# First attention layer: softmax-denominator partial sums moved from a GpSimd/VectorE split to VectorE alone, with one shared semaphore

A Trainium2 kernel in raw Bass, reviewed for correctness before it was run.

## The reference

~~~python
import numpy as np
import jax
import jax.numpy as jnp
def _softmax(x, axis=-1):
    return jax.nn.softmax(x, axis=axis)
def _gelu(x):
    return jax.nn.gelu(x, approximate=True)
def _silu(x):
    return jax.nn.silu(x)
def _sigmoid(x):
    return jax.nn.sigmoid(x)
def _layernorm(x, axis=-1, eps=1e-05):
    m = jnp.mean(x, axis=axis, keepdims=True)
    v = jnp.var(x, axis=axis, keepdims=True)
    return (x - m) / jnp.sqrt(v + eps)
def _scatter_add(tgt, idx, src, axis=0):
    return tgt.at[idx].add(src)
def _segment_sum(src, seg, n):
    return jax.ops.segment_sum(src, seg, n)
kernel_name = 'mk_xattn_ffn_d2_seqx_r4_fa2ed1'
def setup_inputs(seed: int=0):
    np.random.seed(seed)
    _w = jnp.asarray
    def _rec_inputs():
        import jax
        import jax.numpy as jnp
        _rk = jax.random.key(seed)
        x = -0.0005146 + 1 * jax.random.normal(jax.random.fold_in(_rk, 1), (4, 1024, 256), jnp.float32)
        _lenS = 1024 - jax.random.randint(jax.random.fold_in(_rk, 7), (4,), 0, max(1, 1024 // 4) + 1, jnp.int32)
        _lenS2 = 77 - jax.random.randint(jax.random.fold_in(_rk, 8), (4,), 0, max(1, 77 // 4) + 1, jnp.int32)
        _ctx_768P = jax.random.normal(jax.random.fold_in(_rk, 11), (4, 16, 192), jnp.float32)
        _ctx_768c = jax.random.dirichlet(jax.random.fold_in(_rk, 511), 0.3 * jnp.ones((16,), jnp.float32), (4, 77))
        _ctx_768t = jnp.einsum('bsk,bkd->bsd', _ctx_768c, _ctx_768P)
        _ctx_768t = _ctx_768t * jax.lax.rsqrt(jnp.mean(jnp.square(_ctx_768t)) + 1e-12) * 0.953939
        ctx_768 = -0.00040386 + 0.999972 * (_ctx_768t + 0.3 * jax.random.normal(jax.random.fold_in(_rk, 611), (4, 77, 192), jnp.float32))
        _validS = jnp.arange(1024)[None, :] < _lenS[:, None]
        _validS2 = jnp.arange(77)[None, :] < _lenS2[:, None]
        _causal = jnp.tril(jnp.ones((1024, 1024), dtype=bool))
        mask_BxS2_bk0 = jnp.logical_not(jnp.broadcast_to(_validS2[:, :], (4, 77)))
        mask_BxS2_bf1 = jnp.ones((4, 77), dtype=bool)
        return (x, ctx_768, mask_BxS2_bk0, mask_BxS2_bf1)
    x, ctx_768, mask_BxS2_bk0, mask_BxS2_bf1 = _rec_inputs()
    def _L0_xattn_setup():
        import jax, jax.numpy as jnp
        import numpy as np
        DIM_IN, DIM_LAT, DIM_HEAD = (192, 256, 64)
        INNER = max(DIM_LAT, DIM_IN)
        HEADS = INNER // DIM_HEAD
        SCALE = DIM_HEAD ** (-0.5)
        RMS_EPS = 1e-08
        LN_EPS = 1e-05
        def layernorm(x, g, b):
            mu = jnp.mean(x, axis=-1, keepdims=True)
            var = jnp.mean((x - mu) ** 2, axis=-1, keepdims=True)
            return (x - mu) * jax.lax.rsqrt(var + LN_EPS) * g + b
        def rmsnorm(x, gamma):
            norm = jnp.sqrt(jnp.sum(x * x, axis=-1, keepdims=True)) * x.shape[-1] ** (-0.5)
            return x / jnp.maximum(norm, RMS_EPS) * gamma
        key = jax.random.key(seed)
        ks = jax.random.split(key, 12)
        b, n, m = (4, 1024, 128)
        x = jax.random.normal(ks[0], (b, n, DIM_IN), jnp.float32)
        latents = jax.random.normal(ks[1], (b, m, DIM_LAT), jnp.float32)
        mask = jax.random.randint(ks[2], (b, n), 0, 2).astype(bool)
        s = lambda k, sh, fan: jax.random.normal(k, sh, jnp.float32) * fan ** (-0.5)
        return {'x': x, 'latents': latents, 'mask': mask, 'ln_x_g': jnp.ones((DIM_IN,), jnp.float32), 'ln_x_b': jnp.zeros((DIM_IN,), jnp.float32), 'ln_l_g': jnp.ones((DIM_LAT,), jnp.float32), 'ln_l_b': jnp.zeros((DIM_LAT,), jnp.float32), 'qn_g': jnp.ones((DIM_HEAD,), jnp.float32), 'kn_g': jnp.ones((DIM_HEAD,), jnp.float32), 'Wq': s(ks[3], (INNER, DIM_LAT), DIM_LAT), 'Wkv': s(ks[4], (2 * INNER, DIM_IN), DIM_IN), 'Wlkv': s(ks[5], (2 * INNER, DIM_LAT), DIM_LAT), 'Wo': s(ks[6], (DIM_LAT, INNER), INNER), 'bo': jnp.zeros((DIM_LAT,), jnp.float32)}
    _L0_xattn_all = _L0_xattn_setup()
    _L0_xattn_in = {k: v for k, v in _L0_xattn_all.items() if k in ('ln_x_g', 'ln_x_b', 'ln_l_g', 'ln_l_b', 'qn_g', 'kn_g', 'Wq', 'Wkv', 'Wlkv', 'Wo', 'bo')}
    del _L0_xattn_all
    def _L0_ffn_setup():
        import jax, jax.numpy as jnp
        import numpy as np
        B, N, C, F, E, K = (2, 512, 256, 1024, 8, 2)
        key = jax.random.key(seed)
        k = jax.random.split(key, 6)
        xavier1 = float(np.sqrt(6.0 / (C + F)))
        xavier2 = float(np.sqrt(6.0 / (F + C)))
        return {'x': jax.random.normal(k[0], (B, N, C), dtype=jnp.float32), 'router_w': jax.random.normal(k[1], (E, C), dtype=jnp.float32) * 0.01, 'w1': jax.random.uniform(k[2], (E, F, C), dtype=jnp.float32, minval=-xavier1, maxval=xavier1), 'b1': jnp.zeros((E, F), dtype=jnp.float32), 'w2': jax.random.uniform(k[3], (E, C, F), dtype=jnp.float32, minval=-xavier2, maxval=xavier2), 'b2': jnp.zeros((E, C), dtype=jnp.float32)}
    _L0_ffn_all = _L0_ffn_setup()
    _L0_ffn_in = {k: v for k, v in _L0_ffn_all.items() if k in ('router_w', 'w1', 'b1', 'w2', 'b2')}
    del _L0_ffn_all
    def _L1_xattn_setup():
        import jax, jax.numpy as jnp
        import numpy as np
        DIM = 256
        CTX_DIM = 192
        HEADS = 16
        key = jax.random.key(seed)
        ks = jax.random.split(key, 7)
        B, N, M = (4, 1024, 64)
        x = jax.random.normal(ks[0], (B, N, DIM), dtype=jnp.float32)
        context = jax.random.normal(ks[1], (B, M, CTX_DIM), dtype=jnp.float32)
        context_mask = jnp.ones((B, M), dtype=bool)
        s_d = 1.0 / np.sqrt(DIM)
        s_c = 1.0 / np.sqrt(CTX_DIM)
        Wq = jax.random.normal(ks[2], (DIM, DIM), dtype=jnp.float32) * s_d
        Wk = jax.random.normal(ks[3], (CTX_DIM, DIM), dtype=jnp.float32) * s_c
        Wv = jax.random.normal(ks[4], (CTX_DIM, DIM), dtype=jnp.float32) * s_c
        Wo = jax.random.normal(ks[5], (DIM, DIM), dtype=jnp.float32) * s_d
        return {'x': x, 'context': context, 'context_mask': context_mask, 'Wq': Wq, 'Wk': Wk, 'Wv': Wv, 'Wo': Wo}
    _L1_xattn_all = _L1_xattn_setup()
    _L1_xattn_in = {k: v for k, v in _L1_xattn_all.items() if k in ('Wq', 'Wk', 'Wv', 'Wo')}
    del _L1_xattn_all
    def _L1_ffn_setup():
        import jax, jax.numpy as jnp
        import numpy as np
        B, S, D, H, E, TOP_K = (4, 512, 256, 512, 8, 2)
        key = jax.random.key(seed)
        ks = jax.random.split(key, 5)
        scale_d = 1.0 / np.sqrt(D)
        scale_h = 1.0 / np.sqrt(H)
        return {'x': jax.random.normal(ks[0], (B, S, D), dtype=jnp.float32), 'gate_w': jax.random.normal(ks[1], (D, E), dtype=jnp.float32) * scale_d, 'w1': jax.random.normal(ks[2], (E, D, H), dtype=jnp.float32) * scale_d, 'w2': jax.random.normal(ks[3], (E, D, H), dtype=jnp.float32) * scale_d, 'w3': jax.random.normal(ks[4], (E, H, D), dtype=jnp.float32) * scale_h}
    _L1_ffn_all = _L1_ffn_setup()
    _L1_ffn_in = {k: v for k, v in _L1_ffn_all.items() if k in ('gate_w', 'w1', 'w2', 'w3')}
    del _L1_ffn_all
    return {'x': x, 'ctx_768': ctx_768, 'mask_BxS2_bk0': mask_BxS2_bk0, 'mask_BxS2_bf1': mask_BxS2_bf1, 'L0_xattn_ln_x_g': _L0_xattn_in['ln_x_g'], 'L0_xattn_ln_x_b': _L0_xattn_in['ln_x_b'], 'L0_xattn_ln_l_g': _L0_xattn_in['ln_l_g'], 'L0_xattn_ln_l_b': _L0_xattn_in['ln_l_b'], 'L0_xattn_qn_g': _L0_xattn_in['qn_g'], 'L0_xattn_kn_g': _L0_xattn_in['kn_g'], 'L0_xattn_Wq': _L0_xattn_in['Wq'], 'L0_xattn_Wkv': _L0_xattn_in['Wkv'], 'L0_xattn_Wlkv': _L0_xattn_in['Wlkv'], 'L0_xattn_Wo': _L0_xattn_in['Wo'], 'L0_xattn_bo': _L0_xattn_in['bo'], 'L0_ffn_router_w': _L0_ffn_in['router_w'], 'L0_ffn_w1': _L0_ffn_in['w1'], 'L0_ffn_b1': _L0_ffn_in['b1'], 'L0_ffn_w2': _L0_ffn_in['w2'], 'L0_ffn_b2': _L0_ffn_in['b2'], 'L1_xattn_Wq': _L1_xattn_in['Wq'], 'L1_xattn_Wk': _L1_xattn_in['Wk'], 'L1_xattn_Wv': _L1_xattn_in['Wv'], 'L1_xattn_Wo': _L1_xattn_in['Wo'], 'L1_ffn_gate_w': _L1_ffn_in['gate_w'], 'L1_ffn_w1': _L1_ffn_in['w1'], 'L1_ffn_w2': _L1_ffn_in['w2'], 'L1_ffn_w3': _L1_ffn_in['w3']}
def reference(x, ctx_768, mask_BxS2_bk0, mask_BxS2_bf1, L0_xattn_ln_x_g, L0_xattn_ln_x_b, L0_xattn_ln_l_g, L0_xattn_ln_l_b, L0_xattn_qn_g, L0_xattn_kn_g, L0_xattn_Wq, L0_xattn_Wkv, L0_xattn_Wlkv, L0_xattn_Wo, L0_xattn_bo, L0_ffn_router_w, L0_ffn_w1, L0_ffn_b1, L0_ffn_w2, L0_ffn_b2, L1_xattn_Wq, L1_xattn_Wk, L1_xattn_Wv, L1_xattn_Wo, L1_ffn_gate_w, L1_ffn_w1, L1_ffn_w2, L1_ffn_w3):
    import jax
    import jax.numpy as jnp
    def _L0_xattn_ref(x, latents, mask, ln_x_g, ln_x_b, ln_l_g, ln_l_b, qn_g, kn_g, Wq, Wkv, Wlkv, Wo, bo):
        import jax, jax.numpy as jnp
        import numpy as np
        DIM_IN, DIM_LAT, DIM_HEAD = (192, 256, 64)
        INNER = max(DIM_LAT, DIM_IN)
        HEADS = INNER // DIM_HEAD
        SCALE = DIM_HEAD ** (-0.5)
        RMS_EPS = 1e-08
        LN_EPS = 1e-05
        def layernorm(x, g, b):
            mu = jnp.mean(x, axis=-1, keepdims=True)
            var = jnp.mean((x - mu) ** 2, axis=-1, keepdims=True)
            return (x - mu) * jax.lax.rsqrt(var + LN_EPS) * g + b
        def rmsnorm(x, gamma):
            norm = jnp.sqrt(jnp.sum(x * x, axis=-1, keepdims=True)) * x.shape[-1] ** (-0.5)
            return x / jnp.maximum(norm, RMS_EPS) * gamma
        b, n, _ = x.shape
        m = latents.shape[1]
        xn = layernorm(x, ln_x_g, ln_x_b)
        ln = layernorm(latents, ln_l_g, ln_l_b)
        q = ln @ Wq.T
        kv = jnp.concatenate([xn @ Wkv.T, ln @ Wlkv.T], axis=1)
        k, v = (kv[..., :INNER], kv[..., INNER:])
        split_heads = lambda t: t.reshape(t.shape[0], t.shape[1], HEADS, DIM_HEAD).transpose(0, 2, 1, 3)
        q, k, v = (split_heads(q), split_heads(k), split_heads(v))
        qn = rmsnorm(q, qn_g) * SCALE
        kn = rmsnorm(k, kn_g)
        attn = jnp.einsum('bhid,bhjd->bhij', qn, kn)
        full_mask = jnp.pad(mask, ((0, 0), (0, m)), constant_values=True)
        attn = jnp.where(full_mask[:, None, None, :], attn, -jnp.finfo(attn.dtype).max)
        attn = jax.nn.softmax(attn, axis=-1)
        out = jnp.einsum('bhij,bhjd->bhid', attn, v)
        out = out.transpose(0, 2, 1, 3).reshape(b, m, INNER)
        return out @ Wo.T + bo
    def _L0_ffn_ref(x, router_w, w1, b1, w2, b2):
        import jax, jax.numpy as jnp
        import numpy as np
        B, N, C, F, E, K = (2, 512, 256, 1024, 8, 2)
        Bb, Nn, Cc = x.shape
        x_flat = x.reshape(-1, Cc)
        logits = jnp.einsum('tc,ec->te', x_flat, router_w)
        probs = jax.nn.softmax(logits, axis=-1)
        top_w, top_idx = jax.lax.top_k(probs, K)
        top_w = top_w / (jnp.sum(top_w, axis=-1, keepdims=True) + 1e-09)
        h = jnp.einsum('tc,efc->tef', x_flat, w1) + b1[None]
        h = jax.nn.relu(h)
        y = jnp.einsum('tef,ecf->tec', h, w2) + b2[None]
        sel = jnp.take_along_axis(y, top_idx[:, :, None], axis=1)
        out = jnp.einsum('tkc,tk->tc', sel, top_w)
        return out.reshape(Bb, Nn, Cc)
    def _L1_xattn_ref(x, context, context_mask, Wq, Wk, Wv, Wo):
        import jax, jax.numpy as jnp
        import numpy as np
        DIM = 256
        CTX_DIM = 192
        HEADS = 16
        B, N, _ = x.shape
        M = context.shape[1]
        hd = DIM // HEADS
        scale = hd ** (-0.5)
        q = (x @ Wq).reshape(B, N, HEADS, hd).transpose(0, 2, 1, 3)
        k = (context @ Wk).reshape(B, M, HEADS, hd).transpose(0, 2, 1, 3)
        v = (context @ Wv).reshape(B, M, HEADS, hd).transpose(0, 2, 1, 3)
        scores = jnp.einsum('bhid,bhjd->bhij', q, k) * scale
        max_neg = -jnp.finfo(scores.dtype).max
        scores = jnp.where(context_mask[:, None, None, :], scores, max_neg)
        attn = jax.nn.softmax(scores, axis=-1)
        out = jnp.einsum('bhij,bhjd->bhid', attn, v)
        out = out.transpose(0, 2, 1, 3).reshape(B, N, DIM)
        return out @ Wo
    def _L1_ffn_ref(x, gate_w, w1, w2, w3):
        import jax, jax.numpy as jnp
        import numpy as np
        B, S, D, H, E, TOP_K = (4, 512, 256, 512, 8, 2)
        gate_scores = jax.nn.softmax(x @ gate_w, axis=-1)
        top_vals, top_idx = jax.lax.top_k(gate_scores, TOP_K)
        mask = (jax.nn.one_hot(top_idx, E, dtype=x.dtype) * top_vals[..., None]).sum(axis=-2)
        weights = mask / (mask.sum(axis=-1, keepdims=True) + 1e-09)
        g = jax.nn.silu(jnp.einsum('bsd,edh->bseh', x, w1)) * jnp.einsum('bsd,edh->bseh', x, w2)
        expert_out = jnp.einsum('bseh,ehd->bsed', g, w3)
        return jnp.einsum('bse,bsed->bsd', weights, expert_out)
    x = x + _L0_xattn_ref(ctx_768, _layernorm(x, axis=-1), mask_BxS2_bk0, L0_xattn_ln_x_g, L0_xattn_ln_x_b, L0_xattn_ln_l_g, L0_xattn_ln_l_b, L0_xattn_qn_g, L0_xattn_kn_g, L0_xattn_Wq, L0_xattn_Wkv, L0_xattn_Wlkv, L0_xattn_Wo, L0_xattn_bo)
    x = x + _L0_ffn_ref(_layernorm(x, axis=-1), L0_ffn_router_w, L0_ffn_w1, L0_ffn_b1, L0_ffn_w2, L0_ffn_b2)
    x = x + _L1_xattn_ref(_layernorm(x, axis=-1), ctx_768, mask_BxS2_bf1, L1_xattn_Wq, L1_xattn_Wk, L1_xattn_Wv, L1_xattn_Wo)
    x = x + _L1_ffn_ref(_layernorm(x, axis=-1), L1_ffn_gate_w, L1_ffn_w1, L1_ffn_w2, L1_ffn_w3)
    return x
_drawn_inputs = setup_inputs
def setup_inputs(seed=0):
    import zlib
    import numpy as np
    out = dict(_drawn_inputs(seed))
    spreads = {'L0_xattn_ln_x_g': (1.0, 0.6),
     'L0_xattn_ln_x_b': (0.0, 0.348),
     'L0_xattn_ln_l_g': (1.0, 0.2),
     'L0_xattn_ln_l_b': (0.0, 0.1),
     'L0_xattn_qn_g': (1.0, 0.2),
     'L0_xattn_kn_g': (1.0, 0.2),
     'L0_xattn_bo': (0.0, 0.1),
     'L0_ffn_b1': (0.0, 0.1),
     'L0_ffn_b2': (0.0, 0.1)}
    factors = {}
    for name, (base, spread) in spreads.items():
        noise = np.random.default_rng([zlib.crc32(name.encode()), seed]).standard_normal(out[name].shape)
        drawn = base * np.exp(spread * noise) if base else spread * noise
        out[name] = jnp.asarray(drawn.astype(out[name].dtype))
    for name, factor in factors.items():
        out[name] = (out[name] * factor).astype(out[name].dtype)
    return out
~~~

## The kernel before

This version passed the check below.

Parts that the change does not touch are left out, as marked.

~~~python
from contextlib import ExitStack
import concourse.bass as bass
from concourse import mybir
F32 = mybir.dt.float32
F16 = mybir.dt.float16
I32 = mybir.dt.int32
U32 = mybir.dt.uint32
U8 = mybir.dt.uint8
ALU = mybir.AluOpType
ACT = mybir.ActivationFunctionType
AX = mybir.AxisListType
P = 128
B = 4
S = 1024
T = B * S // P
TB = S // P
D = 256
DC = 192
M = 77
MP = 80
LN_EPS = 1e-5
RMS_EPS = 1e-8
MASKED = -1e30
# ... lines 24 to 27 left out
E = 8
F0, F1 = 1024, 512
WS = 64.0
class Names:
    pass
class Mem:
    def __init__(self, nc, stack):
        self.nc, self.stack, self.own = nc, stack, []
    def sb(self, name, shape, dt=F32):
        return self.stack.enter_context(self.nc.sbuf_tensor(name, shape, dt))
    def ps(self, name, shape, dt=F32):
        return self.stack.enter_context(self.nc.psum_tensor(name, shape, dt))
    def sem(self, name):
        handle = self.nc.alloc_semaphore(name=name)
# ... lines 42 to 74 left out
def attention0_inputs(nc, g, a):
    with ExitStack() as st:
# ... lines 77 to 179 left out
        def _(dve):
# ... lines 181 to 201 left out
            dve.wait_ge(v_step, 14)
            dve.tensor_scalar(ss[:], ss[:], 1.0 / HD0, RMS_EPS ** 2, ALU.mult, ALU.max).then_inc(v_step, 1)
            token_rows(T // 2, T)
            dve.wait_ge(x_step, T)
# ... lines 206 to 213 left out
            dve.scalar_tensor_tensor(g.gain[:], gq[:], SCALE0, gk[:], ALU.mult, ALU.mult).then_inc(v_step, 1)
            dve.wait_ge(v_step, 17)
            dve.tensor_reduce(gabs[:], g.gain[:], AX.X, ALU.max, apply_absolute_value=True).then_inc(v_step, 1)
            dve.wait_ge(v_step, 18)
            dve.tensor_scalar(g.shift[:, B:B + 1], gabs[:], -float(HD0), None, ALU.mult).then_inc(v_step, 1)
            dve.tensor_scalar(g.shift[0:M, 0:B], mask[:], 1.0, -MASKED, ALU.subtract, ALU.mult).then_inc(v_step, 1)
            dve.wait_ge(v_step, 20)
            dve.tensor_scalar(g.shift[0:M, 0:B], g.shift[0:M, 0:B], g.shift[0:M, B:B + 1], None,
                              ALU.add).then_inc(v_step, 1)
            dve.wait_ge(hi_done, 1)
            dve.tensor_tensor(khl[:, :, 1, :], kn[:], khl[:, :, 0, :], ALU.subtract).then_inc(v_step, 1)
            dve.wait_ge(v_step, 22)
        @block.tensor
        def _(pe):
            pe.wait_ge(ld_ctx, 16)
            pe.wait_ge(g.consts, 4)
            def turn(src, k0):
                for b in range(B):
                    pe.transpose(tr[:, k0, b * M:(b + 1) * M], src[:, b, 0:P], g.ident[0:M, 0:M])
                    last = pe.transpose(tr[0:DC - P, k0 + 1, b * M:(b + 1) * M], src[:, b, P:DC],
                                        g.ident[0:M, 0:M])
                last.then_inc(t_done, 1)
            turn(ctx, 0)
            pe.wait_ge(v_step, 13)
            turn(zc, 2)
            pe.wait_ge(ev, 4)
            pe.wait_ge(ld_w, 32)
            for b in range(B):
                pe.matmul(kv[:, b, :], lnT[:, 0, b, :], wkv[:, 0, :], start=True, stop=False)
                last = pe.matmul(kv[:, b, :], lnT[0:DC - P, 1, b, :], wkv[0:DC - P, 1, :], start=False, stop=True)
            last.then_inc(kv_done, 1)
            pe.wait_ge(hi_done, 1)
            pe.wait_ge(v_step, 22)
            t16 = tr[:].bitcast(F16)
            for n in range(2):
                for h in range(B * H0):
                    last = pe.transpose(t16[:, 2 * n + h // 8, (h % 8) * MP:(h % 8) * MP + M],
                                        khl[:, h, n:n + 2, :].rearrange("p o d -> p (o d)"), g.ident16[0:M, 0:M])
            last.then_inc(kt_done, 1)
def summarise(dve, g, tmp, ve, twice):
    seen = g.stat_seen
    g.stat_seen += 7
    stats, steps = g.stats, g.stat_steps
    dve.tensor_tensor(tmp[:, 0, :], stats[:, :, 1], stats[:, :, 4], ALU.add).then_inc(steps, 1)
    dve.tensor_tensor(tmp[:, 1, :], stats[:, :, 1], stats[:, :, 4], ALU.subtract).then_inc(steps, 1)
    dve.tensor_tensor(tmp[:, 2, :], stats[:, :, 2], stats[:, :, 5], ALU.add).then_inc(steps, 1)
    dve.wait_ge(steps, seen + 3)
    dve.tensor_scalar(g.mean[:], tmp[:, 0, :], 0.5, None, ALU.mult).then_inc(steps, 1)
    dve.tensor_tensor(tmp[:, 3, :], tmp[:, 1, :], tmp[:, 1, :], ALU.mult).then_inc(steps, 1)
    dve.wait_ge(steps, seen + 5)
    dve.scalar_tensor_tensor(tmp[:, 0, :], tmp[:, 3, :], D / 4, tmp[:, 2, :], ALU.mult, ALU.add).then_inc(steps, 1)
    dve.wait_ge(steps, seen + 6)
    grow, eps = (1.0 + LN_EPS, LN_EPS ** 2) if twice else (1.0, LN_EPS)
    dve.tensor_scalar(ve[:], tmp[:, 0, :], grow / D, eps, ALU.mult, ALU.add).then_inc(steps, 1)
def attention0(nc, g):
    HALF = S // 2
    KT = TB + 1
    UNITS = 4
    STEPS = UNITS * KT
    with ExitStack() as st:
        m = Mem(nc, st)
        z = m.sb("z0", [P, 2, D])
        lnT = m.sb("lnT0", [P, 2, 2, P])
        w, gl, bl, bo, wo = g.wqkv, g.gl, g.bl, g.bo, g.wo
        sq = m.sb("sq0", [P, 2, 2 * D])
        ss = m.sb("ss0", [P, 2, 2 * H0])
        rn = m.sb("rn0", [P, 2, 2 * H0])
        qk = m.sb("qk0", [P, 2, 2 * H0, HD0])
        hl = m.sb("hl0", [P, 2, 2 * H0, 3, HD0], F16)
        qT = m.sb("qT", [P, H0, S], F16)
        kT = m.sb("kT", [P, 2, H0, S], F16)
        v = m.sb("v0", [P, KT, D])
        pr = m.sb("probs", [P, 4, 2, HALF])
        acc = m.sb("acc", [P, 2, 2, HALF])
        oT = m.sb("oT0", [P, 2, HALF])
        rden = m.sb("rden", [P, HALF])
        cshift = m.sb("cshift", [M, 1])
        lo = m.ps("lower_banks", [P, 4, 512])
        mid = m.ps("middle_banks", [P, 2, 512])
        hi = m.ps("upper_banks", [P, 2, 512])
        zT = [lo[:, i, 0:2 * P].rearrange("p (k t) -> p k t", k=2) for i in range(2)]
        pqk = [lo[:, 2 + i, :] for i in range(2)]
        pv = [mid[:, i, 0:D] for i in range(2)]
        t3 = hi[:].bitcast(F16).rearrange("p a (h t) -> p a h t", t=P)
        sc = lo[:].rearrange("p (s j) q -> p s j q", s=2)
        po = [mid[:, i, :] for i in range(2)]
        pden = hi[:, 0, :]
        py = hi[:, 1, :].rearrange("p (c d) -> p c d", c=2)
        def y_bank(i):
            return py if i < 3 else pden.rearrange("p (c d) -> p c d", c=2)
        z_done, t1_done, e1_done, mm_done = m.sem("l_z"), m.sem("l_t1"), m.sem("l_e1"), m.sem("l_mm")
        sq_done, v_ev, ss_done, rn_done, qk_done = m.sem("l_sq"), m.sem("l_v"), m.sem("l_ss"), m.sem("l_rn"), m.sem("l_qk")
        hi_done, lo_done, t3_done, e3_act, e3_dve = m.sem("l_hi"), m.sem("l_lo"), m.sem("l_t3"), m.sem("l_e3a"), m.sem("l_e3v")
        n_done, bo_done, vc_done = m.sem("l_n"), m.sem("l_bo"), m.sem("l_vc")
        s_done, e_done, pv_done = m.sem("a_s"), m.sem("a_e"), m.sem("a_pv")
        acc0, acc1, den_done, r_done = m.sem("a_acc0"), m.sem("a_acc1"), m.sem("a_den"), m.sem("a_r")
        o_done, y_done, x_done, st_done = m.sem("a_o"), m.sem("a_y"), m.sem("a_x"), m.sem("a_st")
        recycle(nc, g, m)
        block = st.enter_context(nc.Block())
        @block.sync
        def _(sp):
            sp.wait_ge(g.marked, 2)
            for zs in g.zs:
                for c in range(C):
                    sp.dma_start(zs.rearrange("(n c p) d -> p n c d", p=P, c=C)[:, :, c, :],
                                 g.zeros[:, c:c + 1, :].to_broadcast([P, NT, ROW // 2])).then_inc(g.cleared, 16)
            for spare in g.spare:
                sp.dma_start(spare.rearrange("(c p) d -> p c d", p=P), g.blank[:]).then_inc(g.cleared, 16)
            sp.wait_ge(g.cleared, 96)
        def rows(k):
            return P if k < TB else M
        LAG = 4
        def pipeline(stages):
            for s in range(-1, TB + LAG):
                for stage, lag, start in stages:
                    if start <= s - lag < TB:
                        stage(s - lag)
        def batches(eng, body):
            with eng.Fori(0, B - 1) as b:
                body(b, True)
            body(B - 1, False)
        @block.tensor
        def _(pe):
            def turn_z(first, l):
                t, i = first + l, l % 2
                pe.wait_ge(z_done, t + 1)
                if l >= 2:
                    pe.wait_ge(e1_done, t - 1)
                for k in range(2):
                    last = pe.transpose(zT[i][:, k, :], z[:, i, k * P:(k + 1) * P], g.ident[:])
                last.then_inc(t1_done, 1)
            def project(first, l):
                t, i = first + l, l % 2
                if l >= 2:
                    pe.wait_ge(qk_done, t - 1)
                    pe.wait_ge(v_ev, t - 1)
                    pe.wait_ge(sq_done, t - 1)
                pe.wait_ge(e1_done, t + 1)
                for k in range(2):
                    pe.matmul(pqk[i], lnT[:, i, k, :], w[:, k, 0:2 * D], start=(k == 0), stop=(k == 1))
                for k in range(2):
                    last = pe.matmul(pv[i], lnT[:, i, k, :], w[:, k, 2 * D:], start=(k == 0), stop=(k == 1))
                last.then_inc(mm_done, 1)
            def turn_parts(first, l):
                t, i = first + l, l % 2
                pe.wait_ge(hi_done, t + 1)
                pe.wait_ge(lo_done, t + 1)
                if l >= 1:
                    pe.wait_ge(e3_act, t)
                    pe.wait_ge(e3_dve, t)
                for h in range(H0):
                    pe.transpose(t3[:, 0, h, :], hl[:, i, h, 0:2, :].rearrange("p o d -> p (o d)"), g.ident16[:])
                for form in range(2):
                    for h in range(H0):
                        last = pe.transpose(t3[:, 1, form * H0 + h, :],
                                            hl[:, i, H0 + h, form:form + 2, :].rearrange("p o d -> p (o d)"), g.ident16[:])
                last.then_inc(t3_done, 1)
            def scores(b, n, fresh):
                u, k = divmod(n, KT)
                half, pair = divmod(u, 2)
                if not fresh:
                    pe.wait_ge(e_done, STEPS * b + n - 1)
                for j in range(2):
                    h = 2 * pair + j
                    q = qT[:, h, half * HALF:(half + 1) * HALF]
                    for form in range(2):
                        if k < TB:
                            kk = kT[:, form, h, k * P:(k + 1) * P]
                        else:
                            kk = g.kctx[:, form, bass.ds(b * H0 + h, 1), 0:M]
                            kk = kk.rearrange("p o m -> p (o m)")
                        last = pe.matmul(sc[0:rows(k), n % 2, j, :], kk, q, start=(form == 0), stop=(form == 1))
                last.then_inc(s_done, 1)
            def values(b, n):
                u, k = divmod(n, KT)
                pair = u % 2
                pe.wait_ge(e_done, STEPS * b + n + 1)
                if k == 0 and u >= 2:
                    pe.wait_ge(o_done, UNITS * b + u - 1)
                for j in range(2):
                    h = 2 * pair + j
                    last = pe.matmul(po[u % 2][j * HD0:(j + 1) * HD0, :], v[0:rows(k), k, h * HD0:(h + 1) * HD0],
                                     pr[0:rows(k), n % 4, j, :], start=(k == 0), stop=(k == KT - 1))
                last.then_inc(pv_done, 1)
            def denominators(b, u):
                pe.wait_ge(acc0, TB * (UNITS * b + u + 1))
                pe.wait_ge(acc1, TB * (UNITS * b + u + 1))
                if u > 0:
                    pe.wait_ge(r_done, UNITS * b + u)
                for j in range(2):
                    last = pe.matmul(pden[j * HD0:(j + 1) * HD0, :], g.ones[:, 0:HD0], acc[:, u % 2, j, :],
                                     start=True, stop=True)
                last.then_inc(den_done, 1)
            def output(b, half):
                pe.wait_ge(o_done, UNITS * b + 2 * half + 2)
                for r in range(2):
                    i = 2 * half + r
                    if 0 < i < 3:
                        pe.wait_ge(x_done, UNITS * b + i)
                    for c in range(2):
                        tok = (2 * r + c) * P
                        for pair in range(2):
                            last = pe.matmul(y_bank(i)[:, c, :], oT[:, pair, tok:tok + P], wo[:, pair, :],
                                             start=(pair == 0), stop=(pair == 1))
                    last.then_inc(y_done, 1)
            def body(b, more):
                first = b * TB
                pipeline([(lambda l: turn_z(first, l), 0, 2), (lambda l: project(first, l), 1, 2),
                          (lambda l: turn_parts(first, l), 4, 0)])
                pe.wait_ge(e3_act, first + TB)
                pe.wait_ge(e3_dve, first + TB)
                pe.wait_ge(vc_done, 2 * b + 2)
                scores(b, 0, True)
                for n in range(STEPS):
                    if n % 2 == 0:
                        scores(b, n + 1, n == 0)
                        if n + 2 < STEPS:
                            scores(b, n + 2, False)
                    values(b, n)
                    u, k = divmod(n, KT)
                    if u > 0 and k == 1:
                        denominators(b, u - 1)
                    if u == 2 and k == 6:
                        output(b, 0)
                if more:
                    turn_z(first + TB, 0)
                denominators(b, UNITS - 1)
                if more:
                    turn_z(first + TB, 1)
                    pe.wait_ge(o_done, UNITS * b + UNITS - 1)
                    project(first + TB, 0)
                output(b, 1)
                if more:
                    project(first + TB, 1)
                pe.wait_ge(x_done, UNITS * b + UNITS)
            turn_z(0, 0)
            turn_z(0, 1)
            project(0, 0)
            project(0, 1)
            batches(pe, body)
        @block.scalar
        def _(act):
            def gain_and_shift(first, l):
                t, i = first + l, l % 2
                act.wait_ge(t1_done, t + 1)
                if l >= 2:
                    act.wait_ge(mm_done, t - 1)
                for k in range(2):
                    last = act.activation(lnT[:, i, k, :], zT[i][:, k, :], ACT.Identity, bias=bl[:, k:k + 1],
                                          scale=gl[:, k:k + 1])
                last.then_inc(e1_done, 1)
            def squares(first, l):
                t, i = first + l, l % 2
                act.wait_ge(mm_done, t + 1)
                if l >= 2:
                    act.wait_ge(ss_done, 2 * t - 2)
                act.activation(sq[:, i, :], pqk[i], ACT.Square).then_inc(sq_done, 1)
                act.copy(v[:, l, :], pv[i]).then_inc(v_ev, 1)
            def high(first, l):
                t, i = first + l, l % 2
                act.wait_ge(n_done, t + 1)
                if l >= 2:
                    act.wait_ge(t3_done, t - 1)
                act.copy(hl[:, i, :, 0:3:2, :],
                         qk[:, i].rearrange("p (h o) d -> p h o d", o=1).to_broadcast([P, 2 * H0, 2, HD0])).then_inc(hi_done, 1)
            def keys_out(first, l):
                act.wait_ge(t3_done, first + l + 1)
                act.copy(kT[:, :, :, l * P:(l + 1) * P], t3[:, 1].rearrange("p (f h) t -> p f h t", f=2)
                         ).then_inc(e3_act, 1)
            def head(first):
                gain_and_shift(first, 0)
                gain_and_shift(first, 1)
                squares(first, 0)
                squares(first, 1)
            def body(b, more):
                first = b * TB
                pipeline([(lambda l: high(first, l), 3, 0), (lambda l: gain_and_shift(first, l), 0, 2),
                          (lambda l: squares(first, l), 1, 2), (lambda l: keys_out(first, l), 4, 0)])
                for n in range(STEPS):
                    k = n % KT
                    act.wait_ge(s_done, STEPS * b + n + 1)
                    if n >= 4:
                        u4, k4 = divmod(n - 4, KT)
                        act.wait_ge(pv_done, STEPS * b + n - 3)
                        act.wait_ge(acc0, TB * (UNITS * b + u4) + max(k4, 1))
                        act.wait_ge(acc1, TB * (UNITS * b + u4) + max(k4, 1))
                    r = rows(k)
                    if n == TB:
                        act.wait_ge(vc_done, 2 * b + 2)
                    bias = g.shift[:, B:B + 1] if k < TB else cshift[:]
                    act.activation(pr[0:r, n % 4], sc[0:r, n % 2], ACT.Exp, bias=bias).then_inc(e_done, 1)
                if more:
                    head(first + TB)
            head(0)
            batches(act, body)
        def sum_up(eng, sem, j, b, n):
            u, k = divmod(n, KT)
            if k == 0:
                return
            eng.wait_ge(e_done, STEPS * b + n + 1)
            if k == 1:
                if u >= 2:
                    eng.wait_ge(den_done, UNITS * b + u - 1)
                eng.tensor_tensor(acc[:, u % 2, j, :], pr[:, (n - 1) % 4, j, :], pr[:, n % 4, j, :],
                                  ALU.add).then_inc(sem, 1)
            else:
                eng.wait_ge(sem, TB * (UNITS * b + u) + k - 1)
                r = rows(k)
                eng.tensor_tensor(acc[0:r, u % 2, j, :], acc[0:r, u % 2, j, :], pr[0:r, n % 4, j, :],
                                  ALU.add).then_inc(sem, 1)
        @block.gpsimd
        def _(pool):
            def root(t, i):
                pool.wait_ge(ss_done, 2 * t + 2)
                pool.tensor_tensor(rn[:, i, :], ss[:, i, :], g.neghalf[:, 0:2 * H0], ALU.pow).then_inc(rn_done, 1)
                pool.wait_ge(z_done, t + 1)
                xt = g.x[:, bass.ds(t, 1), :].rearrange("p o d -> p (o d)")
                pool.tensor_tensor(xt, xt, bo[:], ALU.add).then_inc(bo_done, 1)
            with pool.Fori(0, B) as b:
                pool.wait_ge(mm_done, b * TB + 1)
                pool.tensor_copy(cshift[:], g.shift[0:M, bass.ds(b, 1)]).then_inc(vc_done, 1)
                pool.tensor_copy(v[0:M, TB, :], g.vctx[:, bass.ds(b, 1), :].rearrange("p o d -> p (o d)")).then_inc(vc_done, 1)
                with pool.Fori(0, TB // 2) as n:
                    for i in range(2):
                        root(b * TB + 2 * n + i, i)
                for n in range(STEPS):
                    sum_up(pool, acc1, 1, b, n)
        @block.vector
        def _(dve):
            def center(first, l):
                t, i = first + l, l % 2
                if l >= 2:
                    dve.wait_ge(t1_done, t - 1)
                dve.tensor_scalar(z[:, i:i + 1, :], g.x[:, bass.ds(t, 1), :], g.mean[:, bass.ds(t, 1)],
                                  g.rstd[:, bass.ds(t, 1)], ALU.subtract, ALU.mult).then_inc(z_done, 1)
            def sums(first, l):
                t, i = first + l, l % 2
                dve.wait_ge(sq_done, t + 1)
                dve.tensor_reduce(ss[:, i, :], sq[:, i, :].rearrange("p (h d) -> p h d", d=HD0), AX.X,
                                  ALU.add).then_inc(ss_done, 1)
                dve.wait_ge(ss_done, 2 * t + 1)
                dve.tensor_scalar(ss[:, i, :], ss[:, i, :], 1.0 / HD0, RMS_EPS ** 2, ALU.mult, ALU.max).then_inc(ss_done, 1)
            def norm(first, l):
                t, i = first + l, l % 2
                dve.wait_ge(rn_done, t + 1)
                if l >= 2:
                    dve.wait_ge(hi_done, t - 1)
                dve.tensor_tensor(qk[:, i], pqk[i].rearrange("p (h d) -> p h d", d=HD0),
                                  rn[:, i, :].rearrange("p (h o) -> p h o", o=1).to_broadcast([P, 2 * H0, HD0]),
                                  ALU.mult).then_inc(qk_done, 1)
                dve.wait_ge(qk_done, t + 1)
                dve.tensor_tensor(qk[:, i, 0:H0, :], qk[:, i, 0:H0, :],
                                  g.gain[:].rearrange("p (o d) -> p o d", o=1).to_broadcast([P, H0, HD0]),
                                  ALU.mult).then_inc(n_done, 1)
            def low(first, l):
                t, i = first + l, l % 2
                dve.wait_ge(hi_done, t + 1)
                dve.tensor_tensor(hl[:, i, :, 1, :], qk[:, i], hl[:, i, :, 0, :], ALU.subtract).then_inc(lo_done, 1)
            def queries_out(first, l):
                dve.wait_ge(t3_done, first + l + 1)
                dve.tensor_copy(qT[:, :, l * P:(l + 1) * P], t3[:, 0, 0:H0, :]).then_inc(e3_dve, 1)
            def normalise(b, u):
                half, pair = divmod(u, 2)
                dve.wait_ge(den_done, UNITS * b + u + 1)
                dve.reciprocal(rden[:], pden).then_inc(r_done, 1)
                dve.wait_ge(r_done, UNITS * b + u + 1)
                dve.wait_ge(pv_done, STEPS * b + KT * (u + 1))
                dve.tensor_tensor(oT[:, pair, :], po[u % 2], rden[:], ALU.mult).then_inc(o_done, 1)
            def residual(b, half):
                for r in range(2):
                    i = 2 * half + r
                    dve.wait_ge(y_done, UNITS * b + i + 1)
                    xt = g.x[:, bass.ds(b * TB + 2 * i, 2), :]
                    dve.tensor_tensor(xt, xt, y_bank(i), ALU.add).then_inc(x_done, 1)
                    dve.wait_ge(x_done, UNITS * b + i + 1)
                    for c in range(2):
                        t = bass.ds(b * TB + 2 * i + c, 1)
                        dve.bn_stats(g.stats[:, t, :], g.x[:, t, :]).then_inc(st_done, 1)
            def body(b, more):
                first = b * TB
                pipeline([(lambda l: center(first, l), -1, 2), (lambda l: low(first, l), 3, 0),
                          (lambda l: norm(first, l), 2, 0), (lambda l: sums(first, l), 1, 0),
                          (lambda l: queries_out(first, l), 4, 0)])
                for n in range(STEPS):
                    u, k = divmod(n, KT)
                    sum_up(dve, acc0, 0, b, n)
                    if u > 0 and k == 2:
                        normalise(b, u - 1)
                    if u == 2 and k == 7:
                        residual(b, 0)
                if more:
                    center(first + TB, 0)
                    center(first + TB, 1)
                normalise(b, UNITS - 1)
                residual(b, 1)
            center(0, 0)
            center(0, 1)
            batches(dve, body)
            dve.wait_ge(st_done, T)
def hold(eng, g, sem, value):
    eng.wait_ge(sem, value)
    eng.wait_ge(g.consts, 4)
C = 2
NT = (2 * B * S + E * (C * P - 1)) // (C * P)
SLOTS = NT * C * P
PIECE = 1024
ROW = 2 * D + 8
SPARE = C * P
def route(nc, g, layer, gate, first_pieces, last_pieces):
    R = 4
    GROUP = T // (E // 2)
    assert len(first_pieces) == 2
    late = [(src, dst, e) for src, dst in last_pieces for e in range(E)]
    EACH = T // len(late)
    NP = 2 * E
    with ExitStack() as st:
        m = Mem(nc, st)
        nm = g.name
        stat_tmp = m.sb(nm("stat_tmp"), [P, 4, T])
        stat_ve = m.sb(nm("stat_ve"), [P, T])
        z = m.sb(nm("z"), [P, 4, D])
        zr = m.sb(nm("zr"), [P, R, D])
        zrow = m.sb(nm("zrow"), [P, R, ROW // 2])
        zhl = zrow[:].bitcast(F16)
        stage = m.sb(nm("stage"), [P, 4, PIECE])
        zTs = m.sb(nm("zTs"), [P, 2, 2, P])
        gw = m.sb(nm("gw"), [P, 2, E])
        upper = m.sb(nm("upper"), [P, P])
        rev = m.sb(nm("rev"), [P, E])
        tiles = m.sb(nm("tiles"), [P, NT, E])
        lg, l2, oh0, oh1, wk, wk2, ex = (m.sb(nm(f"r{i}"), [P, T, E]) for i in range(7))
        m0, m1, r0, e1, sm, den, pf = (m.sb(nm(f"c{i}"), [P, T]) for i in range(7))
        cnt, cumt, base = (m.sb(nm(f"e{i}"), [P, E]) for i in range(3))
        cnti, cntj = (m.sb(nm(f"ei{i}"), [P, E], I32) for i in range(2))
        pz = [m.ps(nm(f"pz{i}"), [P, 4, P]) for i in range(2)]
        plg = m.ps(nm("plg"), [P, 512])
        prk = m.ps(nm("prk"), [P, 512])
        ptot = m.ps(nm("ptot"), [P, 512])
        ld, z_done, hi_done, lo_done = m.sem(nm("ld")), m.sem(nm("z_")), m.sem(nm("hi")), m.sem(nm("lo"))
        t_done, ev, lg_done, p_step = m.sem(nm("t")), m.sem(nm("ev")), m.sem(nm("lg")), m.sem(nm("p"))
        v_step, ex_done, rk_done = m.sem(nm("v")), m.sem(nm("ex")), m.sem(nm("rk"))
        meta_done = m.sem(nm("meta"))
        w_ld = [m.sem(nm(f"w_ld{i}")) for i in range(4)]
        w_hi, w_lo, zr_done = m.sem(nm("w_hi")), m.sem(nm("w_lo")), m.sem(nm("zr_"))
        summed, roots = g.stat_seen + 7, g.stat_runs
        g.stat_runs += 2
        sc, before = g.moved, g.moved_before
        g.moved_before += 32 * (T // R)
        recycle(nc, g, m)
        block = st.enter_context(nc.Block())
        @block.sync
        def _(sp):
            sp.dma_start(gw[:], gate.rearrange("(k p) e -> p k e", p=P)).then_inc(ld, 16)
            for b in range(B):
                sp.dma_start(g.rows[layer][b * S:(b + 1) * S, :].rearrange("(t p) d -> p t d", p=P),
                             g.x[:, b * TB:(b + 1) * TB, :]).then_inc(g.x_home, 16)
            def fetch(n, early):
                for r in range(4):
                    src = first_pieces[r % 2][0]
                    if not early:
                        sp.wait_ge(w_lo, 4 * n - 4 + r + 1)
                    sp.dma_start(stage[:, r:r + 1, :].rearrange("p o (k n) -> p (o k) n", k=src(0).shape[1]),
                                 src(2 * n + r // 2)).then_inc(w_ld[r], 16)
            fetch(0, True)
            with sp.Fori(1, E // 2) as n:
                fetch(n, False)
            for j, (src, _, e) in enumerate(late):
                r = j % 4
                sp.wait_ge(w_lo, NP + j - 3)
                sp.dma_start(stage[:, r:r + 1, :].rearrange("p o (k n) -> p (o k) n", k=src(0).shape[1]), src(e)
                             ).then_inc(w_ld[r], 16)
            sp.wait_ge(g.x_home, 16 * B * (layer + 1))
        @block.gpsimd
        def _(pool):
            pool.wait_ge(g.stat_steps, summed)
            for t0, t1 in ((0, 4), (4, T)):
                pool.tensor_tensor(g.rstd[:, t0:t1], stat_ve[:, t0:t1], g.neghalf[:, t0:t1], ALU.pow
                                   ).then_inc(g.stat_roots, 1)
            pool.affine_select(out=upper[:], in_=g.ones[:], compare_op=ALU.is_gt, fill=0.0, base=0,
                               pattern=[[1, P]], channel_multiplier=-1).then_inc(p_step, 1)
            pool.iota(rev[:], pattern=[[-1, E]], base=E, channel_multiplier=0,
# ... lines 695 to 777 left out
        def _(dve):
# ... lines 779 to 830 left out
            for src, top, oh in ((lg, m0, oh0), (l2, m1, oh1)):
                step(dve.tensor_reduce(top[:], src[:], AX.X, ALU.max))
                step(dve.tensor_tensor(wk[:], src[:], over_e(top[:]), ALU.is_equal))
                step(dve.tensor_tensor(wk2[:], wk[:], over_t(rev[:]), ALU.mult))
                step(dve.tensor_reduce(r0[:], wk2[:], AX.X, ALU.max))
                step(dve.tensor_tensor(oh[:], over_t(rev[:]), over_e(r0[:]), ALU.is_equal))
                if src is lg:
# ... lines 838 to 893 left out
CHOSEN = 13
SHIFTED = 15
PLACED = 49
def experts(nc, g, a, layer):
    F = F0 if layer == 0 else F1
    NF = F // P
    NU = 8
    Q = 4
    HQ = NF // 2
    TAIL = 2 * ((NT - 2) // 2)
    with ExitStack() as st:
# ... lines 905 to 933 left out
        up_w, down_w = g.up_w, g.down_w
        def expert_of(eng, i):
            return eng.value_load(g.expert[0:1, bass.ds(i, 1)], min_val=0, max_val=E - 1)
        @block.sync
        def _(sp):
# ... lines 939 to 970 left out
        def _(pe):
# ... lines 972 to 1027 left out
            for i in range(TAIL, NT):
# ... lines 1029 to 1032 left out
                down(i, i % 2, e[i - TAIL], False)
        def steps(eng, body):
            body(0, 0, True)
            body(1, 1, True)
            with eng.Fori(1, NT // 2) as n:
                body(2 * n, 0, False)
                body(2 * n + 1, 1, False)
# ... lines 1040 to 1235 left out
def attention1(nc, g, at):
    R = 4
    LAG = 4
    SLOT = 4
    C = 4
    with ExitStack() as st:
# ... lines 1242 to 1261 left out
        z_done, t_done, zT_ev, q_done, q_ev = (m.sem("b_" + n) for n in ("z", "t", "zTev", "q", "qev"))
        s_done, add_done, max_done, sub_done, e_done = (m.sem("b_" + n) for n in ("s", "add", "max", "sub", "e"))
        sum_done, r_done, n_done = (m.sem("b_" + n) for n in ("sum", "r", "n"))
        pt_done, pt_ev, v_done, o_done, o_ev, y_done, x_done, st_done = (
            m.sem("b_" + n) for n in ("pt", "ptev", "v", "o", "oev", "y", "x", "st"))
# ... lines 1267 to 1270 left out
        block = st.enter_context(nc.Block())
        def steps(eng, body):
            head = LAG + 1
            for c in range(-3, head):
                body(0, 0, c, lambda x: 0 <= x)
            with eng.Fori(0, B - 2) as n:
                for r in range(TB):
                    body(n * TB, n, head + r, lambda x: True)
# ... lines 1279 to 1355 left out
        def _(act):
            def body(base, b0, c, live):
# ... lines 1358 to 1382 left out
                if live(c - 2):
                    i, t = (c - 2) % SLOT, base + c - 2
                    act.wait_ge(sub_done, t + 1)
                    act.activation(s[:, i], s[:, i], ACT.Exp).then_inc(e_done, 1)
            steps(act, body)
        def per_key(x):
            return x.rearrange("p (h o) -> p h o", o=1).to_broadcast([P, H1, M])
        @block.gpsimd
        def _(pool):
            def body(base, b0, c, live):
# ... lines 1393 to 1397 left out
                if live(c - 3):
                    i = (c - 3) % SLOT
                    pool.wait_ge(r_done, base + c - 2)
                    pool.tensor_tensor(s[:, i], s[:, i], per_key(rs[:, i, :]), ALU.mult).then_inc(n_done, 1)
                if live(c - 1):
# ... lines 1403 to 1407 left out
        def _(dve):
# ... lines 1409 to 1428 left out
            def body(base, b0, c, live):
# ... lines 1430 to 1446 left out
                if live(c - 3):
                    i, t = (c - 3) % SLOT, base + c - 3
                    dve.wait_ge(e_done, t + 1)
                    dve.tensor_reduce(sm[:, i, :], s[:, i], AX.X, ALU.add).then_inc(sum_done, 1)
                if live(c - 1):
                    i, t = (c - 1) % SLOT, base + c - 1
                    dve.wait_ge(add_done, t + 1)
                    dve.tensor_reduce(mx[:, i, :], s[:, i], AX.X, ALU.max).then_inc(max_done, 1)
                if live(c - 3):
                    i, t = (c - 3) % SLOT, base + c - 3
                    dve.wait_ge(sum_done, t + 1)
                    dve.reciprocal(rs[:, i, :], sm[:, i, :]).then_inc(r_done, 1)
                if live(c + 2):
                    dve.wait_ge(seen, base + c + 3)
# ... lines 1461 to 1492 left out
def program(nc, a, out):
# ... lines 1494 to 1497 left out
    g.zs = [nc.dram_tensor(f"sorted_tokens{i}", [SLOTS, ROW // 2], F32, kind="Internal").ap() for i in range(2)]
    g.rows = [nc.dram_tensor("token_rows", [B * S + SPARE, D], F32, kind="Internal").ap(), out]
# ... lines 1500 to 1550 left out
def kernel(**inputs):
# ... lines 1552 to 1555 left out
    views = {name[3:]: nc.dram_tensor(name, array.shape, mybir.dt.from_np(array.dtype), kind="ExternalInput").ap()
             for name, array in arrays.items()}
    out = nc.dram_tensor("out_dram", (B * S + SPARE, D), F32, kind="ExternalOutput").ap()
# ... lines 1559 to 1561 left out
~~~

## The change

The running sum of the exponentiated scores was split by head of a pair: VectorE accumulated head 0 and GpSimd accumulated head 1, each with its own semaphore. This version lets VectorE add both heads in one `tensor_tensor` over `[P, 2, HALF]` and replaces `acc0` and `acc1` by one `acc_done`. GpSimd keeps only the small per-batch copies, the reciprocal roots and the output-bias add. That removes slow two-input GpSimd work and port contention, and halves the waits on TensorE and ScalarE.

~~~diff
--- before.py
+++ after.py
@@ -305,9 +305,9 @@
         sq_done, v_ev, ss_done, rn_done, qk_done = m.sem("l_sq"), m.sem("l_v"), m.sem("l_ss"), m.sem("l_rn"), m.sem("l_qk")
         hi_done, lo_done, t3_done, e3_act, e3_dve = m.sem("l_hi"), m.sem("l_lo"), m.sem("l_t3"), m.sem("l_e3a"), m.sem("l_e3v")
         n_done, bo_done, vc_done = m.sem("l_n"), m.sem("l_bo"), m.sem("l_vc")
         s_done, e_done, pv_done = m.sem("a_s"), m.sem("a_e"), m.sem("a_pv")
-        acc0, acc1, den_done, r_done = m.sem("a_acc0"), m.sem("a_acc1"), m.sem("a_den"), m.sem("a_r")
+        acc_done, den_done, r_done = m.sem("a_acc"), m.sem("a_den"), m.sem("a_r")
         o_done, y_done, x_done, st_done = m.sem("a_o"), m.sem("a_y"), m.sem("a_x"), m.sem("a_st")
         recycle(nc, g, m)
         block = st.enter_context(nc.Block())
         @block.sync
@@ -395,10 +395,9 @@
                     last = pe.matmul(po[u % 2][j * HD0:(j + 1) * HD0, :], v[0:rows(k), k, h * HD0:(h + 1) * HD0],
                                      pr[0:rows(k), n % 4, j, :], start=(k == 0), stop=(k == KT - 1))
                 last.then_inc(pv_done, 1)
             def denominators(b, u):
-                pe.wait_ge(acc0, TB * (UNITS * b + u + 1))
-                pe.wait_ge(acc1, TB * (UNITS * b + u + 1))
+                pe.wait_ge(acc_done, TB * (UNITS * b + u + 1))
                 if u > 0:
                     pe.wait_ge(r_done, UNITS * b + u)
                 for j in range(2):
                     last = pe.matmul(pden[j * HD0:(j + 1) * HD0, :], g.ones[:, 0:HD0], acc[:, u % 2, j, :],
@@ -494,10 +493,9 @@
                     act.wait_ge(s_done, STEPS * b + n + 1)
                     if n >= 4:
                         u4, k4 = divmod(n - 4, KT)
                         act.wait_ge(pv_done, STEPS * b + n - 3)
-                        act.wait_ge(acc0, TB * (UNITS * b + u4) + max(k4, 1))
-                        act.wait_ge(acc1, TB * (UNITS * b + u4) + max(k4, 1))
+                        act.wait_ge(acc_done, TB * (UNITS * b + u4) + max(k4, 1))
                     r = rows(k)
                     if n == TB:
                         act.wait_ge(vc_done, 2 * b + 2)
                     bias = g.shift[:, B:B + 1] if k < TB else cshift[:]
@@ -505,23 +503,21 @@
                 if more:
                     head(first + TB)
             head(0)
             batches(act, body)
-        def sum_up(eng, sem, j, b, n):
+        def sum_up(dve, b, n):
             u, k = divmod(n, KT)
             if k == 0:
                 return
-            eng.wait_ge(e_done, STEPS * b + n + 1)
+            dve.wait_ge(e_done, STEPS * b + n + 1)
             if k == 1:
                 if u >= 2:
-                    eng.wait_ge(den_done, UNITS * b + u - 1)
-                eng.tensor_tensor(acc[:, u % 2, j, :], pr[:, (n - 1) % 4, j, :], pr[:, n % 4, j, :],
-                                  ALU.add).then_inc(sem, 1)
+                    dve.wait_ge(den_done, UNITS * b + u - 1)
+                dve.tensor_tensor(acc[:, u % 2], pr[:, (n - 1) % 4], pr[:, n % 4], ALU.add).then_inc(acc_done, 1)
             else:
-                eng.wait_ge(sem, TB * (UNITS * b + u) + k - 1)
+                dve.wait_ge(acc_done, TB * (UNITS * b + u) + k - 1)
                 r = rows(k)
-                eng.tensor_tensor(acc[0:r, u % 2, j, :], acc[0:r, u % 2, j, :], pr[0:r, n % 4, j, :],
-                                  ALU.add).then_inc(sem, 1)
+                dve.tensor_tensor(acc[0:r, u % 2], acc[0:r, u % 2], pr[0:r, n % 4], ALU.add).then_inc(acc_done, 1)
         @block.gpsimd
         def _(pool):
             def root(t, i):
                 pool.wait_ge(ss_done, 2 * t + 2)
@@ -535,10 +531,8 @@
                 pool.tensor_copy(v[0:M, TB, :], g.vctx[:, bass.ds(b, 1), :].rearrange("p o d -> p (o d)")).then_inc(vc_done, 1)
                 with pool.Fori(0, TB // 2) as n:
                     for i in range(2):
                         root(b * TB + 2 * n + i, i)
-                for n in range(STEPS):
-                    sum_up(pool, acc1, 1, b, n)
         @block.vector
         def _(dve):
             def center(first, l):
                 t, i = first + l, l % 2
@@ -595,9 +589,9 @@
                           (lambda l: norm(first, l), 2, 0), (lambda l: sums(first, l), 1, 0),
                           (lambda l: queries_out(first, l), 4, 0)])
                 for n in range(STEPS):
                     u, k = divmod(n, KT)
-                    sum_up(dve, acc0, 0, b, n)
+                    sum_up(dve, b, n)
                     if u > 0 and k == 2:
                         normalise(b, u - 1)
                     if u == 2 and k == 7:
                         residual(b, 0)
~~~

## The check

The check is the build for the chip, then a run in the instruction-level simulator with its race detector on. The run must end, and the outputs must be finite and agree with the reference within bounds. The ways it can end:

A. it passes
B. a data race: two accesses to the same memory (SBUF, PSUM or DRAM) that nothing orders, a PSUM bank conflict among them
C. a semaphore race: a wait that different increments can meet, or an increment or clear that is not ordered with a wait and can change what the wait sees
D. deadlock or hang: instructions wait on each other for ever, whether the build finds the cycle, the simulator stops, or the run times out
E. NaN or inf turns up in an output or on the way
F. wrong values: finite, but they differ from the reference by more than the check allows
G. a read of memory that was never written or still holds another tile's data, or an access out of bounds
H. the build refuses the kernel: no space, an operand or instruction that the hardware rules do not allow, or a check of the builder such as low-precision accumulation
I. the chip stops the program with an error

## The review, before the run

**`acc` and `acc_done`.** VectorE increments once per step with k = 1..8, so 8 per unit, 32 per batch and 128 in all.
- `denominators(b, u)` waits for `TB * (UNITS * b + u + 1)`, which is the k = 8 add of unit u. Safe.
- The in-place add waits for `TB * (UNITS * b + u) + k - 1`, the previous add. Safe.
- Reuse of `acc[:, u % 2]` waits for `den_done >= UNITS * b + u - 1`, the denominators of unit u-2. For u = 0 and 1 of the next batch, `normalise(b, 3)` has already waited for `UNITS * b + 4`. Safe.

**`pr`.** Step n overwrites slot n % 4 after `pv_done >= STEPS * b + n - 3` and after the add that read step n-4. `max(k4, 1)` covers k4 = 0, which is consumed by the k = 1 add. Across batches, TensorE's `x_done` wait precedes the next `scores`. Safe.

**Shapes.** `acc[:, u % 2]` and `pr[:, n % 4]` are both `[P, 2, 512]` fp32. The last step uses rows 0..76 on all operands. Numerics are unchanged.

**Deadlock.** VectorE's order of adds, `normalise` and `residual` is as before. The adds of unit u-1 come before `denominators(b, u - 1)` needs them, and `residual(b, 0)` at n = 25 waits on an output issued at n = 24. No cycle.

**What GpSimd's removed loop used to order.** GpSimd now leaves batch b right after its eight `root` calls.
- `v[0:M, TB, :]` for b+1 is written after `mm_done >= (b+1) * TB + 1`. That increment comes from `project(first + TB, 0)`, which TensorE issues after `values(b, 35)`. Safe.
- `cshift` is last read by the exponential at n = 35. Its `e_done` is waited for by `values(b, 35)`, which precedes the same `project`. Safe.
- `rn` and `ss` reuse is ordered by `ss_done` and `rn_done` as before.
- `g.x` is the doubtful buffer. `root` executes `pool.tensor_tensor(xt, xt, bo[:], ALU.add).then_inc(bo_done, 1)`. `residual` on VectorE later executes `dve.tensor_tensor(xt, xt, y_bank(i), ALU.add)` on the same rows. No line of `attention0` waits on `bo_done`.

In the old version the order came by way of `acc1`. GpSimd's adds into `acc` followed all eight bias adds in its queue. The chain was `acc1`, `denominators`, `den_done`, `normalise`, `o_done`, `output`, `y_done`, `residual`. That chain is now gone.

GpSimd's remaining signals are `rn_done` and `vc_done`. The GPSIMD reference in the Trainium skill says an instruction's completion needs all eight cores, and each core takes its queue in order. A later increment therefore covers earlier GpSimd instructions.

`norm(first, 7)` waits for `rn_done >= first + 8`, the pow of tile 7, which covers the bias adds of tiles 0..6. The bias add of tile 7 comes after that pow.

The next GpSimd signal is `vc_done` of batch b+1, and nobody waits for it before `residual(b, 1)`. The batch-b wait, `vc_done >= 2 * b + 2`, is met by copies issued before batch b's roots.

So with b = 0, GpSimd's read and write of `g.x[:, 7, :]` and VectorE's read and write of rows 6..7 (`i = 3`, `bass.ds(b * TB + 2 * i, 2)`) have no ordering path for row 7. Tiles 15, 23 and 31 repeat it.

In time, the bias add should land long before the residual, so the values would probably be right. A detector that follows semaphores should still report it.

**Semaphore races.** Each remaining semaphore has one incrementing engine in this block. Safe.

**Least trusted place:** the bias add in `root` on the last token tile of each batch against `residual(b, 1)`.

A 13%, B 80%, C 2%, D 1%, E 0.5%, F 2%, G 0.5%, H 0.5%, I 0.5%.

Forecast: B

## The result

The version failed with a data race.

~~~text
RaceCondition: Single-core race (core 0)
READ(x_sb) without proper synchronization with prior op WRITE(x_sb) which is Pool instruction #35, but this READ is only synchronized with Pool instructions through #34.
Prior Instruction I-2287 :  PL TensorTensor out=[dt.float32@x_sb_set:R[Pool_tmp_2292][[8192, 128], [1, 256]]] in=[dt.float32@x_sb_set:R[Pool_tmp_2292][[8192, 128], [1, 256]], dt.float32@bo_row_set:[[256, 128], [1, 256]]] op=AluOpType.add  update:S[l_bo]++1
Current Instruction I-2889 : DVE TensorTensor wait:S[a_y]>=R[DVE_tmp_2864] out=[dt.float32@x_sb_set:R[DVE_tmp_2434][[8192, 128], [1, 512]]] in=[dt.float32@x_sb_set:R[DVE_tmp_2434][[8192, 128], [1, 512]], dt.float32@upper_banks_set:[[1024, 128], [1, 512]]] op=AluOpType.add  update:S[a_x]++1
~~~

## The repair

A later version passed the same check. Against the failing version:

~~~diff
--- before.py
+++ after.py
@@ -568,18 +568,19 @@
                 dve.tensor_copy(qT[:, :, l * P:(l + 1) * P], t3[:, 0, 0:H0, :]).then_inc(e3_dve, 1)
             def normalise(b, u):
                 half, pair = divmod(u, 2)
                 dve.wait_ge(den_done, UNITS * b + u + 1)
                 dve.reciprocal(rden[:], pden).then_inc(r_done, 1)
                 dve.wait_ge(r_done, UNITS * b + u + 1)
                 dve.wait_ge(pv_done, STEPS * b + KT * (u + 1))
                 dve.tensor_tensor(oT[:, pair, :], po[u % 2], rden[:], ALU.mult).then_inc(o_done, 1)
             def residual(b, half):
+                dve.wait_ge(bo_done, TB * b + TB)
                 for r in range(2):
                     i = 2 * half + r
                     dve.wait_ge(y_done, UNITS * b + i + 1)
                     xt = g.x[:, bass.ds(b * TB + 2 * i, 2), :]
                     dve.tensor_tensor(xt, xt, y_bank(i), ALU.add).then_inc(x_done, 1)
                     dve.wait_ge(x_done, UNITS * b + i + 1)
                     for c in range(2):
                         t = bass.ds(b * TB + 2 * i + c, 1)
                         dve.bn_stats(g.stats[:, t, :], g.x[:, t, :]).then_inc(st_done, 1)
~~~

## Why

**The fault.** GpSimd's `root` adds the output bias into the token rows: `pool.tensor_tensor(xt, xt, bo[:], ALU.add).then_inc(bo_done, 1)`. VectorE's `residual` later reads and writes the same rows: `dve.tensor_tensor(xt, xt, y_bank(i), ALU.add).then_inc(x_done, 1)`. No printed line of `attention0` waits for `bo_done`. The order used to come from elsewhere.

**What the old version had.** GpSimd ran `sum_up(pool, acc1, 1, b, n)` after the eight `root` calls of a batch, so each `acc1` increment came behind all eight bias adds. `denominators` waited for `acc1`. Then `den_done`, `normalise`, `o_done`, `output` and `y_done` carried the order on to `residual`. The change deletes the GpSimd loop and the `acc1` waits, and that path goes with them.

**What is left.** Each `root` call issues the pow, which increments `rn_done`, then the bias add, which increments `bo_done`.
- In batch b, `norm(first, 7)` has t = 8b + 7 and waits for `rn_done` to reach 8b + 8. That covers the pow of tile 8b + 7 and every GpSimd instruction ahead of it, so the bias adds of tiles 8b to 8b + 6 are covered.
- The bias add of tile 8b + 7 stands one instruction behind that pow and is not covered.
- After that add's own `bo_done`, which nothing waits for, the next GpSimd signal, if there is another batch, is that batch's `vc_done`. Nothing ahead of `residual(b, 1)` waits for it.

With half = 1 and r = 1, `residual` has i = 3. It takes rows 8b + 6 and 8b + 7 and meets the uncovered add on the second.

**The tool's message.** The gap is exactly one: the VectorE read is synchronised through Pool #34 and the write is Pool #35. This fits pow and add of the same tile. The earlier instruction is an add of `bo_row` over one row of 256, with `update:S[l_bo]++1`. The later one adds 512 elements from `upper_banks` and updates `a_x`, which is the residual add over two rows.

**The repair.** The only changed line is `dve.wait_ge(bo_done, TB * b + TB)` at the head of `residual`; everything else in the diff is context. `bo_done` rises once per tile, so 8b + 8 means that every bias add of batch b is complete. VectorE can then neither read nor write the rows early.

This is a real cure, because the consumer now waits on the producer's own completion. It does not deadlock: the `root` calls wait for `ss_done` and `z_done`, both of which VectorE raises before the batch's score loop, and the copies ahead of them wait for an `mm_done` that TensorE raises without waiting for that batch's residual. For half 0 the wait is stronger than needed, since rows 8b to 8b + 3 were already covered. For half 1 it is already met by then.

The moved accumulation, `acc_done` and the merged `tensor_tensor` shapes are not at fault. The repaired version keeps them and passes.

**Not settled.** The register in `wait:S[a_y]>=R[DVE_tmp_2864]` points to the looped body rather than the separate last batch. It was the first trip: a batch has 18 such Pool instructions (two copies, eight pows, eight bias adds), so in the second the uncovered add would be at least Pool #36, and the Pool instructions of earlier blocks only raise that number. The run stopped at the race, so it does not show whether any value came out wrong.

## On a chip

Nothing in the failing code orders the two adds, and the Trainium skill's architecture overview says that engines run in parallel and synchronise only through semaphores, so an overlap could lose the bias or the attention output for a batch's last token tile. By the code the bias add directly follows a pow that VectorE has waited for, and a whole score loop separates it from the residual add, so harm is possible but unlikely. No chip run is shown.

## The review in hindsight

The review was right, in both letter and place. The deciding step was to ask what the removed GpSimd loop used to order, and then to look for a wait on `bo_done` and find none.

It then counted how far the remaining signal reaches: `norm(first, 7)` "covers the bias adds of tiles 0..6", and the add of tile 7 "comes after that pow". The tool's gap between #34 and #35 agrees with that count.

One small slip: it names `vc_done` of batch b+1 as the next GpSimd signal while also listing tile 31. The last batch has no such later signal in this block, which leaves the conclusion unchanged.

## What to carry to other kernels

When work is taken off an engine, list every signal that work raised and ask what earlier instructions in the same queue those signals also covered. A semaphore that is incremented but never waited for, as `bo_done` was, may mark a buffer whose order hangs on something else. Count the surviving signal to the exact instruction: in GpSimd's queue a wait on the pow covers the compute instructions before it, not the add right behind it. Have the consumer wait on the producer's own completion, as the repair does.
